# Filler matmuls that keep the tensor engine's clock up, placed in idle spots of the attention pipeline and before the expert phase

A Trainium2 kernel in raw Bass, reviewed for correctness before it was run.

## The reference

~~~python
import numpy as np
import jax
import jax.numpy as jnp
def _softmax(x, axis=-1):
    return jax.nn.softmax(x, axis=axis)
def _gelu(x):
    return jax.nn.gelu(x, approximate=True)
def _silu(x):
    return jax.nn.silu(x)
def _sigmoid(x):
    return jax.nn.sigmoid(x)
def _layernorm(x, axis=-1, eps=1e-05):
    m = jnp.mean(x, axis=axis, keepdims=True)
    v = jnp.var(x, axis=axis, keepdims=True)
    return (x - m) / jnp.sqrt(v + eps)
def _scatter_add(tgt, idx, src, axis=0):
    return tgt.at[idx].add(src)
def _segment_sum(src, seg, n):
    return jax.ops.segment_sum(src, seg, n)
kernel_name = 'mk_decoder_preln_d1_seqx_r4_0ad0e3'
def setup_inputs(seed: int=0):
    np.random.seed(seed)
    _w = jnp.asarray
    def _rec_inputs():
        import jax
        import jax.numpy as jnp
        _rk = jax.random.key(seed)
        x = -0.0002928 + 1 * jax.random.normal(jax.random.fold_in(_rk, 1), (8, 512, 256), jnp.float32)
        _lenS = 512 - jax.random.randint(jax.random.fold_in(_rk, 7), (8,), 0, max(1, 512 // 4) + 1, jnp.int32)
        _lenS2 = 512 - jax.random.randint(jax.random.fold_in(_rk, 8), (8,), 0, max(1, 512 // 4) + 1, jnp.int32)
        _ctx_512P = jax.random.normal(jax.random.fold_in(_rk, 11), (8, 16, 128), jnp.float32)
        _ctx_512c = jax.random.dirichlet(jax.random.fold_in(_rk, 511), 0.3 * jnp.ones((16,), jnp.float32), (8, 512))
        _ctx_512t = jnp.einsum('bsk,bkd->bsd', _ctx_512c, _ctx_512P)
        _ctx_512t = _ctx_512t * jax.lax.rsqrt(jnp.mean(jnp.square(_ctx_512t)) + 1e-12) * 0.953939
        ctx_512 = 0.00222621 + 0.99962 * (_ctx_512t + 0.3 * jax.random.normal(jax.random.fold_in(_rk, 611), (8, 512, 128), jnp.float32))
        return (x, ctx_512)
    x, ctx_512 = _rec_inputs()
    def _L0_attn_setup():
        import jax, jax.numpy as jnp
        import numpy as np
        D_MODEL = 256
        N_HEADS = 16
        HEAD_DIM = D_MODEL // N_HEADS
        ROPE_BASE = 10000.0
        def _rope_cos_sin(seq_len, dtype):
            half = HEAD_DIM // 2
            theta = 1.0 / ROPE_BASE ** (jnp.arange(half, dtype=jnp.float32) / half)
            freqs = jnp.arange(seq_len, dtype=jnp.float32)[:, None] * theta[None, :]
            cos = jnp.repeat(jnp.cos(freqs), 2, axis=-1).astype(dtype)
            sin = jnp.repeat(jnp.sin(freqs), 2, axis=-1).astype(dtype)
            return (cos[None, None, :, :], sin[None, None, :, :])
        def _rotate_half(x):
            x_even = x[..., ::2]
            x_odd = x[..., 1::2]
            return jnp.stack((-x_odd, x_even), axis=-1).reshape(x.shape)
        key = jax.random.key(seed)
        k1, k2, k3, k4, k5 = jax.random.split(key, 5)
        bsz, seq_len = (4, 512)
        s = 1.0 / np.sqrt(D_MODEL)
        return {'x': jax.random.normal(k1, (bsz, seq_len, D_MODEL), dtype=jnp.float32), 'W_qkv': jax.random.uniform(k2, (3 * D_MODEL, D_MODEL), minval=-s, maxval=s, dtype=jnp.float32), 'b_qkv': jax.random.uniform(k3, (3 * D_MODEL,), minval=-s, maxval=s, dtype=jnp.float32), 'W_out': jax.random.uniform(k4, (D_MODEL, D_MODEL), minval=-s, maxval=s, dtype=jnp.float32), 'b_out': jax.random.uniform(k5, (D_MODEL,), minval=-s, maxval=s, dtype=jnp.float32)}
    _L0_attn_all = _L0_attn_setup()
    _L0_attn_in = {k: v for k, v in _L0_attn_all.items() if k in ('W_qkv', 'b_qkv', 'W_out', 'b_out')}
    del _L0_attn_all
    def _L0_xattn_setup():
        import jax, jax.numpy as jnp
        import numpy as np
        B, T, TC, C, CC, H = (2, 512, 128, 256, 128, 16)
        D = C // H
        def _heads(t):
            b, l, _ = t.shape
            return t.reshape(b, l, H, D).transpose(0, 2, 1, 3)
        key = jax.random.key(seed)
        ks = jax.random.split(key, 18)
        w = lambda k, i, o: jax.random.normal(k, (i, o), jnp.float32) / np.sqrt(i).astype(np.float32)
        return {'x': jax.random.normal(ks[0], (B, T, C), jnp.float32), 'cross_input': jax.random.normal(ks[1], (B, TC, CC), jnp.float32), 'Wk': w(ks[2], C, C), 'bk': jnp.zeros((C,), jnp.float32), 'Wq': w(ks[3], C, C), 'bq': jnp.zeros((C,), jnp.float32), 'Wv': w(ks[4], C, C), 'bv': jnp.zeros((C,), jnp.float32), 'Wck': w(ks[5], CC, C), 'bck': jnp.zeros((C,), jnp.float32), 'Wcq': w(ks[6], C, C), 'bcq': jnp.zeros((C,), jnp.float32), 'Wcv': w(ks[7], CC, C), 'bcv': jnp.zeros((C,), jnp.float32), 'Wp': w(ks[8], C, C), 'bp': jnp.zeros((C,), jnp.float32)}
    _L0_xattn_all = _L0_xattn_setup()
    _L0_xattn_in = {k: v for k, v in _L0_xattn_all.items() if k in ('Wk', 'bk', 'Wq', 'bq', 'Wv', 'bv', 'Wck', 'bck', 'Wcq', 'bcq', 'Wcv', 'bcv', 'Wp', 'bp')}
    del _L0_xattn_all
    def _L0_ffn_setup():
        import jax, jax.numpy as jnp
        import numpy as np
        key = jax.random.key(seed)
        k1, k2, k3, k4 = jax.random.split(key, 4)
        B, T, M = (4, 512, 256)
        E, F = (16, 1024)
        x = jax.random.normal(k1, (B, T, M), dtype=jnp.float32) * 0.02
        Wg = jax.random.normal(k2, (M, E), dtype=jnp.float32) * 0.02
        w1 = jax.random.normal(k3, (E, M, F), dtype=jnp.float32) * 0.02
        w2 = jax.random.normal(k4, (E, F, M), dtype=jnp.float32) * 0.02
        return {'x': x, 'Wg': Wg, 'w1': w1, 'w2': w2}
    _L0_ffn_all = _L0_ffn_setup()
    _L0_ffn_in = {k: v for k, v in _L0_ffn_all.items() if k in ('Wg', 'w1', 'w2')}
    del _L0_ffn_all
    return {'x': x, 'ctx_512': ctx_512, 'L0_attn_W_qkv': _L0_attn_in['W_qkv'], 'L0_attn_b_qkv': _L0_attn_in['b_qkv'], 'L0_attn_W_out': _L0_attn_in['W_out'], 'L0_attn_b_out': _L0_attn_in['b_out'], 'L0_xattn_Wk': _L0_xattn_in['Wk'], 'L0_xattn_bk': _L0_xattn_in['bk'], 'L0_xattn_Wq': _L0_xattn_in['Wq'], 'L0_xattn_bq': _L0_xattn_in['bq'], 'L0_xattn_Wv': _L0_xattn_in['Wv'], 'L0_xattn_bv': _L0_xattn_in['bv'], 'L0_xattn_Wck': _L0_xattn_in['Wck'], 'L0_xattn_bck': _L0_xattn_in['bck'], 'L0_xattn_Wcq': _L0_xattn_in['Wcq'], 'L0_xattn_bcq': _L0_xattn_in['bcq'], 'L0_xattn_Wcv': _L0_xattn_in['Wcv'], 'L0_xattn_bcv': _L0_xattn_in['bcv'], 'L0_xattn_Wp': _L0_xattn_in['Wp'], 'L0_xattn_bp': _L0_xattn_in['bp'], 'L0_ffn_Wg': _L0_ffn_in['Wg'], 'L0_ffn_w1': _L0_ffn_in['w1'], 'L0_ffn_w2': _L0_ffn_in['w2']}
def reference(x, ctx_512, L0_attn_W_qkv, L0_attn_b_qkv, L0_attn_W_out, L0_attn_b_out, L0_xattn_Wk, L0_xattn_bk, L0_xattn_Wq, L0_xattn_bq, L0_xattn_Wv, L0_xattn_bv, L0_xattn_Wck, L0_xattn_bck, L0_xattn_Wcq, L0_xattn_bcq, L0_xattn_Wcv, L0_xattn_bcv, L0_xattn_Wp, L0_xattn_bp, L0_ffn_Wg, L0_ffn_w1, L0_ffn_w2):
    import jax
    import jax.numpy as jnp
    def _L0_attn_ref(x, W_qkv, b_qkv, W_out, b_out):
        import jax, jax.numpy as jnp
        import numpy as np
        D_MODEL = 256
        N_HEADS = 16
        HEAD_DIM = D_MODEL // N_HEADS
        ROPE_BASE = 10000.0
        def _rope_cos_sin(seq_len, dtype):
            half = HEAD_DIM // 2
            theta = 1.0 / ROPE_BASE ** (jnp.arange(half, dtype=jnp.float32) / half)
            freqs = jnp.arange(seq_len, dtype=jnp.float32)[:, None] * theta[None, :]
            cos = jnp.repeat(jnp.cos(freqs), 2, axis=-1).astype(dtype)
            sin = jnp.repeat(jnp.sin(freqs), 2, axis=-1).astype(dtype)
            return (cos[None, None, :, :], sin[None, None, :, :])
        def _rotate_half(x):
            x_even = x[..., ::2]
            x_odd = x[..., 1::2]
            return jnp.stack((-x_odd, x_even), axis=-1).reshape(x.shape)
        bsz, seq_len, _ = x.shape
        qkv = x @ W_qkv.T + b_qkv
        qkv = qkv.reshape(bsz, seq_len, 3, N_HEADS, HEAD_DIM)
        q = jnp.transpose(qkv[:, :, 0], (0, 2, 1, 3))
        k = jnp.transpose(qkv[:, :, 1], (0, 2, 1, 3))
        v = jnp.transpose(qkv[:, :, 2], (0, 2, 1, 3))
        cos, sin = _rope_cos_sin(seq_len, x.dtype)
        q = q * cos + _rotate_half(q) * sin
        k = k * cos + _rotate_half(k) * sin
        attn = jnp.einsum('bhqd,bhkd->bhqk', q, k) / jnp.sqrt(jnp.asarray(HEAD_DIM, x.dtype))
        attn = jax.nn.softmax(attn, axis=-1)
        out = jnp.einsum('bhqk,bhkd->bhqd', attn, v)
        out = jnp.transpose(out, (0, 2, 1, 3)).reshape(bsz, seq_len, D_MODEL)
        return out @ W_out.T + b_out
    def _L0_xattn_ref(x, cross_input, Wk, bk, Wq, bq, Wv, bv, Wck, bck, Wcq, bcq, Wcv, bcv, Wp, bp):
        import jax, jax.numpy as jnp
        import numpy as np
        B, T, TC, C, CC, H = (2, 512, 128, 256, 128, 16)
        D = C // H
        def _heads(t):
            b, l, _ = t.shape
            return t.reshape(b, l, H, D).transpose(0, 2, 1, 3)
        scale = np.float32(1.0 / np.sqrt(D))
        q = _heads(x @ Wq + bq)
        k = _heads(x @ Wk + bk)
        v = _heads(x @ Wv + bv)
        att = jnp.einsum('bhqd,bhkd->bhqk', q, k) * scale
        causal = jnp.tril(jnp.ones((T, T), bool))
        att = jnp.where(causal[None, None], att, -jnp.inf)
        y = jnp.einsum('bhqk,bhkd->bhqd', jax.nn.softmax(att, axis=-1), v)
        qc = _heads(x @ Wcq + bcq)
        kc = _heads(cross_input @ Wck + bck)
        vc = _heads(cross_input @ Wcv + bcv)
        attc = jnp.einsum('bhqd,bhkd->bhqk', qc, kc) * scale
        y = y + jnp.einsum('bhqk,bhkd->bhqd', jax.nn.softmax(attc, axis=-1), vc)
        y = y.transpose(0, 2, 1, 3).reshape(x.shape[0], T, C)
        return y @ Wp + bp
    def _L0_ffn_ref(x, Wg, w1, w2):
        import jax, jax.numpy as jnp
        import numpy as np
        d = x.shape[-1]
        xr = x.reshape(-1, d)
        S = xr.shape[0]
        E = Wg.shape[1]
        C = (S + E - 1) // E
        gate = jax.nn.softmax(xr @ Wg, axis=-1)
        idx = jnp.argmax(gate, axis=1)
        gates_s = jnp.take_along_axis(gate, idx[:, None], axis=1)[:, 0]
        onehot = jax.nn.one_hot(idx, E, dtype=jnp.int32)
        loc = jnp.sum((jnp.cumsum(onehot, axis=0) - 1) * onehot, axis=1)
        valid = loc < C
        loc_pad = jnp.minimum(loc, C)
        dispatched = jnp.zeros((E, C + 1, d), dtype=x.dtype).at[idx, loc_pad].set(xr)
        dispatched = dispatched[:, :C]
        h = jax.nn.relu(jnp.einsum('ecm,emf->ecf', dispatched, w1))
        expert_out = jnp.einsum('ecf,efm->ecm', h, w2)
        gathered = expert_out[idx, jnp.minimum(loc, C - 1)]
        combined = gathered * (gates_s * valid.astype(x.dtype))[:, None]
        return combined.reshape(x.shape)
    x = x + _L0_attn_ref(_layernorm(x, axis=-1), L0_attn_W_qkv, L0_attn_b_qkv, L0_attn_W_out, L0_attn_b_out)
    x = x + _L0_xattn_ref(_layernorm(x, axis=-1), ctx_512, L0_xattn_Wk, L0_xattn_bk, L0_xattn_Wq, L0_xattn_bq, L0_xattn_Wv, L0_xattn_bv, L0_xattn_Wck, L0_xattn_bck, L0_xattn_Wcq, L0_xattn_bcq, L0_xattn_Wcv, L0_xattn_bcv, L0_xattn_Wp, L0_xattn_bp)
    x = x + _L0_ffn_ref(_layernorm(x, axis=-1), L0_ffn_Wg, L0_ffn_w1, L0_ffn_w2)
    return x
_drawn_inputs = setup_inputs
def setup_inputs(seed=0):
    import zlib
    import numpy as np
    out = dict(_drawn_inputs(seed))
    spreads = {'L0_xattn_bk': (0.0, 0.8),
     'L0_xattn_bq': (0.0, 0.62),
     'L0_xattn_bv': (0.0, 0.1),
     'L0_xattn_bck': (0.0, 0.8),
     'L0_xattn_bcq': (0.0, 0.405),
     'L0_xattn_bcv': (0.0, 0.1),
     'L0_xattn_bp': (0.0, 0.1)}
    factors = {'L0_ffn_Wg': 5.061, 'L0_ffn_w1': 5.865, 'L0_ffn_w2': 4.868}
    for name, (base, spread) in spreads.items():
        noise = np.random.default_rng([zlib.crc32(name.encode()), seed]).standard_normal(out[name].shape)
        drawn = base * np.exp(spread * noise) if base else spread * noise
        out[name] = jnp.asarray(drawn.astype(out[name].dtype))
    for name, factor in factors.items():
        out[name] = (out[name] * factor).astype(out[name].dtype)
    return out
~~~

## The kernel before

This version passed the check below.

Parts that the change does not touch are left out, as marked.

~~~python
from contextlib import ExitStack
import numpy as np
import concourse.bass as bass
from concourse import mybir
F32 = mybir.dt.float32
F16 = mybir.dt.float16
BF16 = mybir.dt.bfloat16
U32 = mybir.dt.uint32
ALU = mybir.AluOpType
ACT = mybir.ActivationFunctionType
AX_X = mybir.AxisListType.X
P = 128
NB, T, D, DC = 8, 512, 256, 128
H, HD = 16, 16
TT = T // P
FT = D // P
GH = 4
NG = H // GH
SLOTS = NG * TT * 2
S_UNITS = H * TT
RING_S = RING_K = 3
LEAD = 12
E, CAP, F = 16, NB * T // 16, 1024
FF = F // P
PART = 64
STACK = 3 * HD
MROWS = STACK + 2
PAIRS = H // 2
S_BANKS = ((1, 2), (0, 1), (2, 0)) * 10 + ((1, 2), (1, 0))
WSCALE = 16.0
MSCALE = 1024.0
SM_SCALE = HD ** -0.5
P_RING = 4
FILL_SLOTS = (18, 20, 22, 24, 26, 28)
PACKED = 16 * 2 * FT
NO_ROW = 65536
NEG = -1e30
LN_EPS = 1e-5
def q_from(kind, kt):
    return kt * P if kind == "B" else 0
class Body:
    def __init__(self, kind, prev, nxt, nx2, n, dn=0, route=False):
        self.kind, self.prev, self.nxt, self.nx2, self.route = kind, prev, nxt, nx2, route
        self.parity = n % 2
        self.fin = prev if prev in ("A", "C") else None
        self.attn_slot = 16 if kind else 7
        self.scatter_slots = (26, 27, 28, 28, 29, 30, 31, 31) if kind else (28,) * 8
        self.ln_slot, self.norm_slot = (5, 9) if nx2 == "B" else (2, 6)
        self.load_slots = (6, 7, 8, 9, 11, 12, 15, 16) if kind else (2, 2, 3, 3, 4, 4, 5, 5)
        self.n, self.dn = n, dn
        self.base, self.stride, self.i = {}, {}, 0
    def at(self, sem, k=0):
        return self.base[sem] + self.i * self.stride.get(sem, 0) + k if self.stride.get(sem, 0) \
            else self.base[sem] + k
    def batch(self, ahead=0):
        n = self.n + ahead
        if n < NB:
            return n + self.dn * self.i if self.dn else n
        b = (n - NB) // 2
        return b + (self.dn // 2) * self.i if self.dn else b
    def counts(self):
        c, run, prep, had = {}, self.kind is not None, self.nxt, self.prev is not None
        c["scores_q"] = c["max_done"] = (2 * (SLOTS - LEAD) if run else 0) + (2 * LEAD if prep else 0)
        groups = (3 if run else 0) + (1 if prep else 0)
        c["negmax_hi"] = c["negmax_rows"] = groups
        c["negmax_in_0"] = 32 * ((1 if run else 0) + (1 if prep else 0))
        c["negmax_in_1"] = 64 if run else 0
        c["scores_k"] = c["exp_done"] = 2 * SLOTS if run else 0
        c["av_done"] = self.av_count(SLOTS - 1)
        c["av_out"] = (3 if run else 0) + (1 if had else 0)
        c["packed_0"] = PACKED * 2 if run else 0
        c["packed_1"] = (PACKED if run else 0) + (PACKED if had else 0)
        c["recip_done"] = c["attn_mul"] = int(had)
        c["attn_hi"] = c["attn_out"] = int(self.fin is not None)
        c["recip_stored"] = 16 * int(had)
        c["recip_in"] = 16 * FT * int(had)
        c["attn_sum"] = int(self.prev == "C")
        c["jobs_done"] = len(self.jobs())
        ln = int(self.nx2 in ("A", "B"))
        rt = int(self.route)
        c["bn_done"] = c["ln_var"] = c["ln_rstd"] = c["ln_out"] = ln + rt
        c["ln_step"] = 3 * (ln + rt)
        c["x_bias"] = ln
# ... lines 84 to 93 left out
        c["v_out"] = 4 if prep else 0
        c["x_out"] = 2 if self.fin else 0
        c["zT_out"] = 2 * rt
        c["route_dve"] = ROUTE_STEPS * rt
        c["route_exp"] = c["onehot_out"] = c["index_out"] = c["gate_set"] = rt
        c["scattered"] = c["back_scattered"] = 16 * TT * rt
        c["back_set"] = rt
        c["x_stored"] = 16 * rt
        return c
    def av(self, t):
# ... lines 104 to 106 left out
        half = (t + 1) % 2
        unit = (t - 3 - half) % SLOTS
        first = q_from(kind, unit % 8 // 2)
        q0, q1 = max(first, half * T // 2), (half + 1) * T // 2
# ... lines 111 to 113 left out
    def jobs(self):
# ... lines 115 to 126 left out
        if self.fin:
            out += [(23 + (self.nx2 == "B"), "out", 0), (27, "out", 1)] if self.kind else [(8, "out", 0), (9, "out", 1)]
        if self.route:
            out += [(19, "zT", 0), (20, "zT", 1), (22, "logits", 0), (25, "count", 0)]
        return sorted(out, key=lambda j: j[0])
    def freed(self, idx):
# ... lines 133 to 137 left out
        if name == "negmax":
            return "negmax_rows", (j if j else 4) if self.kind else 1
        return {"xT": ("xT_lo", j + 1), "ctxT": ("ctxT_lo", 1), "zT": ("zT_out", j + 1), "v": ("v_out", 2 * j + 2),
                "out": ("x_out", j + 1), "logits": ("route_dve", 2),
                "count": ("route_dve", 12)}[name]
ROUTE_STEPS = 18
LOADS = [(qk, hh, rows, kept) for qk, halves in ((0, ((0, 0, 1), (1, 0, 2))), (1, ((0, 0, 2), (2, 1, 1))))
         for rows, kept in ((half[0], half[1:]) for half in halves) for hh in range(2)]
def plan():
    blocks = [
# ... lines 148 to 154 left out
        (1, [Body("C", "B", "B", "C", 9)]),
        (1, [b for n in range(10, 22, 2) for b in (Body("B", "C", "C", "B", n), Body("C", "B", "B", "C", n + 1, route=True))]),
        (1, [Body("B", "C", "C", None, 22)]),
        (1, [Body("C", "B", None, None, 23, route=True)]),
        (1, [Body(None, "C", None, None, 24, route=True)]),
    ]
    total = {}
    for times, bodies in blocks:
        cycle = {}
        for b in bodies:
            for s, k in b.counts().items():
                b.base[s] = total.get(s, 0) + cycle.get(s, 0)
                cycle[s] = cycle.get(s, 0) + k
        for b in bodies:
            b.stride = dict(cycle) if times > 1 else {}
        for s, k in cycle.items():
            total[s] = total.get(s, 0) + k * times
    return blocks, total
def stretches(eng, blocks):
    for times, bodies in blocks:
# ... lines 175 to 183 left out
def need(eng, sem, value):
    if not isinstance(value, int) or value > 0:
        eng.wait_ge(sem, value)
def build(nc, a):
    blocks, total = plan()
    ctx = ExitStack()
    with ctx:
        def sb(name, shape, dt):
            return ctx.enter_context(nc.sbuf_tensor(name, shape, dt))
        def sem(name):
            return ctx.enter_context(nc.semaphore(name))
        parts_dram = nc.dram_tensor("parts_scratch", [2, 2, 2, 2, HD, PAIRS * T], F16).ap()
        recip_dram = nc.dram_tensor("recip_scratch", [H, T], F32).ap()
        rows_dram = nc.dram_tensor("rows_scratch", [E * CAP, D], F32).ap()
        back_dram = nc.dram_tensor("back_scratch", [E * CAP, D + 2], F32).ap()
        psS = ctx.enter_context(nc.psum_tensor("psS", [P, RING_S, T], F32))
        psK = ctx.enter_context(nc.psum_tensor("psK", [P, RING_K, T], F32))
        psO = ctx.enter_context(nc.psum_tensor("psO", [P, T], F32))
        psM = ctx.enter_context(nc.psum_tensor("psM", [P, T], F32))
        X = sb("X", [P, NB, TT * D], F32)
# ... lines 204 to 206 left out
        V = sb("V", [P, 2, TT, H * 2 * HD], F32)
# ... lines 208 to 210 left out
        U = sb("U", [P, 2, T], F32)
# ... lines 212 to 215 left out
        attn = sb("attn", [P, 2, FT, T], F16)
        wo1 = sb("wo1", [P, 2, FT, D], F16)
        wx = sb("wx", [P, 4, 2, FT, D], F16)
        wc = sb("wc", [P, 2, 2, D], F16)
# ... lines 220 to 295 left out
        def s_unit(b, t, j):
            u = 2 * (t + LEAD) + j
            later = u >= S_UNITS
            return later, u % S_UNITS, 2 * t + j if b.kind else 2 * t + j - 2 * (SLOTS - LEAD)
        def pair_of(u):
            return u // 8, u % 8 // 2
# ... lines 302 to 304 left out
        def product(out, left, right, ks):
            steps = [(k, x, y) for k in ks for x, y in products]
            for k, x, y in steps:
                mm = nc.tensor.matmul(out, left(x, k), right(y, k), start=(k, x, y) == steps[0], stop=(k, x, y) == steps[-1])
            return mm
        def stack_of(parity, q_or_k):
# ... lines 311 to 328 left out
        def _(sp):
# ... lines 330 to 355 left out
            for b in stretches(sp, blocks):
                np_ = 1 - b.parity
                jobs = b.jobs()
                for t in range(SLOTS):
                    if b.n == -1 and t == 0:
                        load_weights()
# ... lines 362 to 370 left out
                    if 0 <= b.n <= 5 and t in FILL_SLOTS and 6 * b.n + FILL_SLOTS.index(t) < 33:
                        sp.wait_ge(s["av_done"], b.at("av_done", b.av_count(t)))
                        clear(6 * b.n + FILL_SLOTS.index(t))
                    if b.route and t == 14:
                        need(sp, s["x_out"], b.at("x_out", 2 if b.fin else 0))
                        gb = b.batch(-1) if b.kind is None else b.batch(-2)
                        sp.dma_start(a["out"][bass.ds(gb, 1)].rearrange("o (t p) d -> p (o t) d", p=P),
# ... lines 378 to 391 left out
                    if g is not None and t != 6:
# ... lines 393 to 395 left out
                        if mine and g == 0:
                            need(sp, s["attn_mul"], b.at("attn_mul", int(b.prev is not None)))
                        for ft in range(FT):
                            sp.dma_start(packed[2 * HD * g:2 * HD * (g + 1), ft, :],
# ... lines 400 to 402 left out
                    if t == 5 and b.prev:
                        sp.wait_ge(s["recip_done"], b.at("recip_done", 1))
                        sp.dma_start(recip_dram.rearrange("h (c t) -> (h c) t", c=8), recip[:, :]).then_inc(s["recip_stored"], 16)
                        sp.wait_ge(s["recip_stored"], b.at("recip_stored", 16))
                        for ft in range(FT):
                            sp.dma_start(recipB[:, ft, :],
                                         recip_dram.rearrange("(f h o) t -> f h o t", f=FT, o=1)[ft].to_broadcast([8, HD, T])
                                         ).then_inc(s["recip_in"], 16)
                    if b.nxt and t in b.load_slots:
                        sp.wait_ge(s["parts_stored"], b.at("parts_stored"))
# ... lines 413 to 433 left out
                                             parts[:, qk, ft, half, :]).then_inc(s["parts_stored"], 16)
                    if b.n == 23 and t == 16:
                        sp.wait_ge(rows_zero, 16 * 33)
                        for c in range(2):
                            sp.dma_start(w1_sb[c], a["L0_ffn_w1"][c].rearrange("(k p) f -> p k f", p=P)).then_inc(ew1_in[c], 16)
                            sp.dma_start(w2_sb[c], a["L0_ffn_w2"][c].rearrange("(k p) m -> p k m", p=P)).then_inc(ew2_in[c], 16)
            sp.wait_ge(s["scattered"], total["scattered"])
            def load_rows(e, c):
                sp.dma_start(rows_sb[c], rows_dram[bass.ds(e * CAP, CAP), :].rearrange("(s p) m -> p s m", p=P)
                             ).then_inc(rows_in[c], 16)
            for c in range(2):
                load_rows(c, c)
            with sp.Fori(0, E // 2 - 1) as i:
                for c in range(2):
                    need(sp, rowsT_done, i * 2 + c + 1)
                    load_rows(i * 2 + 2 + c, c)
                    need(sp, w1_lo, i * 2 + c + 1)
                    sp.dma_start(w1_sb[c], a["L0_ffn_w1"][bass.ds(i * 2 + 2 + c, 1)].rearrange("o (k p) f -> p (o k) f", p=P)
                                 ).then_inc(ew1_in[c], 16)
                    need(sp, w2_lo, i * 2 + c + 1)
                    sp.dma_start(w2_sb[c], a["L0_ffn_w2"][bass.ds(i * 2 + 2 + c, 1)].rearrange("o (k p) m -> p (o k) m", p=P)
                                 ).then_inc(ew2_in[c], 16)
            sp.wait_ge(s["x_stored"], total["x_stored"])
            for c in range(2):
                sp.wait_ge(put_done[c], 16 * E)
        @block.tensor
        def _(pe):
            pe.wait_ge(cst_in, 16)
            pe.wait_ge(wqkv_in, 16 * 8)
            for b in stretches(pe, blocks):
                np_ = 1 - b.parity
                if b.n == -1:
                    pe.wait_ge(cst_set, 15)
                if b.n == 0:
                    pe.wait_ge(v_ones, 2)
                    pe.wait_ge(w_lo, 5)
                jobs = b.jobs()
                for t in range(SLOTS):
                    av = b.av(t)
                    if av:
                        prev, unit, q0, q1, first = av
                        par = np_ if prev else b.parity
                        g, kt = unit // 8, unit % 8 // 2
                        if first:
                            need(pe, s["exp_done"], b.at("exp_done", 0 if prev else 2 * unit + 4))
                            if not prev and unit == 0:
                                pe.wait_ge(s["v_out"], b.at("v_out"))
                            if kt == 0:
                                need(pe, s["av_out"], b.at("av_out", int(b.prev is not None) + g))
                        for i in range(GH):
                            mm = nc.tensor.matmul(psO[32 * i:32 * i + 32, q0:q1], v_of(par)[:, kt, 2 * g + i % 2 + PAIRS * (i // 2), :],
                                                  probs[:, (unit + i % 2) % P_RING, i // 2, q0:q1],
                                                  start=kt == 0 and q0 == 0, stop=kt == TT - 1, skip_group_check=True)
                        mm.then_inc(s["av_done"], 1)
                    def maxima():
# ... lines 489 to 494 left out
                        if later and u == 0:
                            if b.n in (-1, 0):
                                pe.wait_ge(stack_set, 16 * 4)
                            pe.wait_ge(s["stack_in"], b.at("stack_in", 16 * len(LOADS)))
                        need(pe, s["max_done"], b.at("max_done", k - 1))
                        n = (qt + 1) * P if kind == "B" else T
                        banks = S_BANKS[u // 2]
                        for hh in range(2):
                            rows = slice(PART * hh, PART * hh + STACK)
                            mm = nc.tensor.matmul(psS[:, banks[hh], 0:n], stack_of(par, 0)[rows, hp, qt * P:(qt + 1) * P],
                                                  stack_of(par, 1)[rows, hp, 0:n], start=True, stop=kind != "B",
                                                  skip_group_check=kind == "B")
                            if kind != "B":
                                mm.then_inc(s["scores_q"], 1)
                        if kind == "B":
                            for hh in range(2):
                                rows = slice(PART * hh, PART * (hh + 1))
                                nc.tensor.matmul(psS[:, banks[hh], n - P:n], unit_a[rows, :], mask_q[rows, :], start=False,
                                                 stop=False, skip_group_check=True)
                            for hh in range(2):
                                rows = slice(PART * hh, PART * (hh + 1))
                                mm = nc.tensor.matmul(psS[:, banks[hh], n - PART:n], unit_b[rows, :], mask_q[rows, 0:PART],
                                                      start=False, stop=True, skip_group_check=True)
                                mm.then_inc(s["scores_q"], 1)
                    def exponents():
                        if not b.kind:
                            return
                        g, kt, w = t // 8, t % 8 // 2, 2 * t
                        if t % 8 == 0:
                            pe.wait_ge(s[f"negmax_in_{g % 2}"], b.at(f"negmax_in_{g % 2}", (0, 32, 32, 64)[g]))
                        need(pe, s["exp_done"], b.at("exp_done", w - 1))
                        q0 = q_from(b.kind, kt)
                        hp = 2 * g + t % 2
                        banks = S_BANKS[t]
                        for hh in range(2):
                            rows = slice(PART * hh, PART * hh + MROWS)
                            mm = nc.tensor.matmul(psK[:, banks[hh], q0:T], stack_of(b.parity, 1)[rows, hp, kt * P:(kt + 1) * P],
                                                  stack_of(b.parity, 0)[rows, hp, q0:T],
                                                  start=True, stop=b.kind != "B", skip_group_check=b.kind == "B")
                            if b.kind != "B":
                                mm.then_inc(s["scores_k"], 1)
                        if b.kind == "B":
                            for hh in range(2):
                                rows = slice(PART * hh, PART * (hh + 1))
                                nc.tensor.matmul(psK[:, banks[hh], q0:q0 + PART], unit_a[rows, :], mask_k[rows, PART:P], start=False,
                                                 stop=False, skip_group_check=True)
                            for hh in range(2):
                                rows = slice(PART * hh, PART * (hh + 1))
                                mm = nc.tensor.matmul(psK[:, banks[hh], q0:q0 + P], unit_b[rows, :], mask_k[rows, :], start=False,
                                                      stop=True, skip_group_check=True)
                                mm.then_inc(s["scores_k"], 1)
                    maxima()
                    exponents()
                    for idx, (slot, name, j) in enumerate(jobs):
                        if slot != t:
                            continue
                        freed = b.freed(idx - 1)
                        need(pe, s[freed[0]], b.at(*freed))
                        if name == "xT" or name == "zT":
                            route = name == "zT"
                            ln_no = int(b.nx2 in ("A", "B")) + 1 if route else 1
                            pe.wait_ge(s["ln_out"], b.at("ln_out", ln_no))
                            for tt in range(TT):
                                mm = nc.tensor.transpose(psM[:, tt * P:(tt + 1) * P], xn[:, tt, j * P:(j + 1) * P], ident)
                        elif name == "ctxT":
                            pe.wait_ge(s["ctx_in"], b.at("ctx_in", 16))
                            for tt in range(TT):
                                mm = nc.tensor.transpose(psM[:, tt * P:(tt + 1) * P], ctx_sb[:, tt, :], ident)
                        elif name == "proj":
                            ft, qk = j // 2, j % 2
                            if j == 0 and b.nx2 != "C":
                                pe.wait_ge(s["xT_lo"], b.at("xT_lo", 2))
                                if b.n < 0:
                                    pe.wait_ge(w_lo, 1)
                            if b.nx2 == "C" and qk == 1:
                                pe.wait_ge(s["ctxT_lo"], b.at("ctxT_lo", 1))
                                mm = product(psM[:, :], lambda x, k: wc[:, 0, x, ft * P:(ft + 1) * P],
                                             lambda y, k: ctxT[:, y, :], range(1))
                            else:
                                def w(x, k):
                                    if b.nx2 == "A":
                                        return wqkv[:, x, k, qk * D + ft * P:qk * D + (ft + 1) * P]
                                    return wx[:, 3 if b.nx2 == "C" else qk, x, k, ft * P:(ft + 1) * P]
                                mm = product(psM[:, :], w, lambda y, k: xT[:, y, k, :], range(FT))
# ... lines 579 to 589 left out
                        elif name == "negmax":
                            k = j if b.kind and j else (4 if b.kind else 1)
                            g = j if b.kind else 0
                            pe.wait_ge(s["max_done"], b.at("max_done", 2 * (8 * ((j or 4) - 1) + 4) if b.kind else 16))
                            mm = nc.tensor.transpose(psM[0:TT * GH, 0:P], negmax[:, g % 2, :], ident)
                        elif name == "out":
                            pe.wait_ge(s["attn_out"], b.at("attn_out", 1))
                            w = wo1 if b.fin == "A" else wp
                            for i in range(2):
                                tt = 2 * j + i
                                mm = product(psM[:, i * D:(i + 1) * D], lambda x, k: attn[:, x, k, tt * P:(tt + 1) * P],
                                             lambda y, k: w[:, y, k, :], range(FT))
                        elif name == "logits":
                            pe.wait_ge(s["zT_out"], b.at("zT_out", 2))
                            pe.wait_ge(w_in, 16 * 9)
                            for tt in range(TT):
                                for k in range(FT):
                                    mm = nc.tensor.matmul(psM[:, tt * E:(tt + 1) * E], zT[:, k, tt * P:(tt + 1) * P],
                                                          wg[:, k, :], start=k == 0, stop=k == FT - 1)
                        elif name == "count":
                            pe.wait_ge(s["onehot_out"], b.at("onehot_out", 1))
                            for tt in range(TT + 1):
                                for o in range(min(tt + 1, TT)):
                                    w = tri if o == tt else ones_bf[:, :]
                                    mm = nc.tensor.matmul(psM[:, tt * E:(tt + 1) * E], w, onehot[:, o * E:(o + 1) * E],
                                                          start=o == 0, stop=o == min(tt, TT - 1))
                        mm.then_inc(s["jobs_done"], 1)
            pe.wait_ge(s["route_dve"], total["route_dve"])
            pe.wait_ge(s["av_out"], total["av_out"])
            def transpose_rows(c, loaded, free):
                pe.wait_ge(rows_in[c], loaded)
                need(pe, rows_lo, free)
                for m in range(FT):
                    for st in range(2):
                        mm = nc.tensor.transpose(psR[c][:, m * CAP + st * P:m * CAP + (st + 1) * P],
                                                 rows_sb[c][:, st, m * P:(m + 1) * P], ident)
                mm.then_inc(rowsT_done, 1)
            def hidden(e, c):
                pe.wait_ge(w1_lo, e + 1)
                pe.wait_ge(rows_lo, e + 1)
                for f2 in range(FF // 2):
                    need(pe, hid_lo, e * 4 + f2 - 3)
                    for i in range(2):
                        f = 2 * f2 + i
                        mm = product(psH[f2][:, i * CAP:(i + 1) * CAP], lambda x, k: w1_parts[c][:, x, k, f * P:(f + 1) * P],
                                     lambda y, k: rowsT[c][:, y, k, :], range(FT))
                    mm.then_inc(hid_done, 1)
            def output(e, c, free):
                pe.wait_ge(w2_lo, e + 1)
                pe.wait_ge(hid_lo, e * 4 + 4)
                need(pe, y_out, free)
                for st in range(2):
                    mm = product(psY[c][:, st * D:(st + 1) * D], lambda x, f: hT[c][:, x, f, st * P:(st + 1) * P],
                                 lambda y, f: w2_parts[c][:, y, f, :], range(FF))
                mm.then_inc(y_done, 1)
# ... lines 645 to 664 left out
        def _(act):
# ... lines 666 to 673 left out
            for b in stretches(act, blocks):
# ... lines 675 to 677 left out
                jobs = b.jobs()
                for t in range(SLOTS):
                    if b.n == -1 and t == 9:
                        act.wait_ge(w_in, 16 * 9)
                        for dst, src in to_split[1][0:4]:
                            nc.scalar.mul(dst, src, WSCALE).then_inc(w_hi, 1)
                    if b.fin and t == b.attn_slot:
                        act.wait_ge(*((s["attn_mul"], b.at("attn_mul", 1)) if b.fin == "A" else
                                      (s["attn_sum"], b.at("attn_sum", 1))))
                        need(act, s["x_out"], b.at("x_out"))
                        nc.scalar.copy(attn[:, 0, :, :], recipB[:, :, :]).then_inc(s["attn_hi"], 1)
                    if b.n == 24 and t == 3:
                        act.wait_ge(s["av_done"], total["av_done"])
                        act.wait_ge(s["x_stored"], b.at("x_stored"))
                        act.wait_ge(s["back_set"], b.at("back_set"))
# ... lines 693 to 706 left out
                    if b.kind:
# ... lines 708 to 710 left out
                        for i in range(2):
                            act.wait_ge(s["scores_k"], b.at("scores_k", 2 * t + i + 1))
                            nc.scalar.activation(probs[:, t % P_RING, i, q0:T], psK[:, S_BANKS[t][i], q0:T], ACT.Exp,
                                                 scale=SM_SCALE / (1 if b.kind == "A" else WSCALE ** 2)
                                                 ).then_inc(s["exp_done"], 1)
                    for idx, (slot, name, j) in enumerate(jobs):
                        if slot == t and name in ("xT", "zT", "ctxT", "proj", "negmax"):
                            act.wait_ge(s["jobs_done"], b.at("jobs_done", idx + 1))
                            if name == "xT":
                                need(act, s["v_out"], b.at("v_out"))
                                nc.scalar.copy(xT[:, 0, j, :], psM[:, :]).then_inc(s["xT_out"], 1)
                            elif name == "zT":
                                nc.scalar.copy(zT[:, j, :], psM[:, :]).then_inc(s["zT_out"], 1)
                            elif name == "ctxT":
                                nc.scalar.copy(ctxT[:, 0, :], psM[:, :]).then_inc(s["ctxT_out"], 1)
# ... lines 726 to 754 left out
            def relu_high(e, c, f2):
# ... lines 756 to 758 left out
                nc.scalar.activation(hT[c][:, 0, 2 * f2:2 * f2 + 2, :], psH[f2].rearrange("p (f s) -> p f s", f=2), ACT.Relu
                                     ).then_inc(hid_hi, 1)
            def step(e, c, loaded, ahead=True):
                relu_high(e, c, 0)
                if ahead:
# ... lines 764 to 780 left out
        def _(dve):
# ... lines 782 to 793 left out
            def layernorm(b, batch, t, first, k):
# ... lines 795 to 797 left out
                if t == first + 1:
# ... lines 799 to 811 left out
                    nc.vector.tensor_scalar(lnt[:, 6, :], lnt[:, 4, :], 1.0 / D, LN_EPS, ALU.mult, ALU.add
                                            ).then_inc(s["ln_var"], 1)
                if t in (first + 2, first + 3):
                    dve.wait_ge(s["ln_rstd"], b.at("ln_rstd", k))
                    need(dve, s["scattered"], b.at("scattered"))
                    need(dve, s["xT_out"], b.at("xT_out", 2 * (k - 1)))
# ... lines 818 to 822 left out
            for b in stretches(dve, blocks):
# ... lines 824 to 826 left out
                for t in range(SLOTS):
# ... lines 828 to 831 left out
                    for j in range(2):
# ... lines 833 to 842 left out
                        nc.vector.tensor_reduce(negmax[:, g % 2, at:at + 1], psS[:, S_BANKS[u // 2][j], 0:n], AX_X, ALU.max,
                                                negate=True).then_inc(s["max_done"], 1)
                    if t == 5 and b.prev:
                        dve.wait_ge(s["packed_0"], b.at("packed_0"))
                        dve.wait_ge(s["packed_1"], b.at("packed_1", PACKED))
                        need(dve, s["recip_stored"], b.at("recip_stored"))
                        nc.vector.reciprocal(recip[:, :], sums[:, :]).then_inc(s["recip_done"], 1)
                    if b.n == 24 and t == 5:
                        for c in range(2):
# ... lines 852 to 891 left out
                    for idx, (slot, name, j) in enumerate(jobs):
# ... lines 893 to 915 left out
                        elif name == "v":
                            dve.wait_ge(s["jobs_done"], done)
                            for i in range(2):
                                tt = 2 * j + i
# ... lines 920 to 924 left out
                        elif name == "out":
                            dve.wait_ge(s["jobs_done"], done)
                            need(dve, s["x_bias"], b.at("x_bias", 0))
                            xs = X[:, bass.ds(b.batch(-1), 1), 2 * j * D:2 * (j + 1) * D].rearrange("p o d -> p (o d)")
                            nc.vector.scalar_tensor_tensor(out=xs, in0=psM[:, :], scalar=1.0 / WSCALE, in1=xs,
                                                           op0=ALU.mult, op1=ALU.add).then_inc(s["x_out"], 1)
                    if b.route:
                        layernorm(b, b.batch(-1) if b.kind is None else b.batch(-2), t, 12, ln + 1)
# ... lines 933 to 958 left out
                        if t == 25:
# ... lines 960 to 973 left out
                            nc.vector.tensor_tensor(scatter_to[:, :], rs[:, 8, :], rs[:, 9, :], ALU.add
                                                    ).then_inc(s["index_out"], 1)
                            nc.vector.tensor_scalar(token_no, token_no, -float(T), None, ALU.add)
            def rows_low(e, c):
# ... lines 978 to 1015 left out
        def _(pool):
# ... lines 1017 to 1021 left out
            def rstd_of(b, k):
                need(pool, s["ln_var"], b.at("ln_var", k))
                nc.gpsimd.tensor_tensor(rstd[:, :], lnt[:, 6, :], minus_half[:, :], ALU.pow).then_inc(s["ln_rstd"], 1)
            for b in stretches(pool, blocks):
                jobs = b.jobs()
                ln = int(b.nx2 in ("A", "B"))
                for t in range(SLOTS):
# ... lines 1029 to 1037 left out
                    if t == b.norm_slot and b.prev:
                        pool.wait_ge(s["recip_in"], b.at("recip_in", 16 * FT))
                        pool.wait_ge(s["packed_0"], b.at("packed_0"))
                        pool.wait_ge(s["packed_1"], b.at("packed_1", PACKED))
                        nc.gpsimd.tensor_tensor(attn_b if b.prev == "B" else recipB[:, :, :], packed[:, :, :],
                                                recipB[:, :, :], ALU.mult).then_inc(s["attn_mul"], 1)
                        if b.prev == "C":
                            pool.wait_ge(s["attn_mul"], b.at("attn_mul", 1))
                            nc.gpsimd.tensor_tensor(recipB[:, :, :], attn_b, recipB[:, :, :], ALU.add
                                                    ).then_inc(s["attn_sum"], 1)
                    if b.fin and t == b.attn_slot + int(b.kind is not None):
                        pool.wait_ge(s["attn_hi"], b.at("attn_hi", 1))
                        nc.gpsimd.tensor_tensor(attn[:, 1, :, :], recipB[:, :, :], attn[:, 0, :, :], ALU.subtract
                                                ).then_inc(s["attn_out"], 1)
# ... lines 1052 to 1078 left out
                    if b.route and t == b.scatter_slots[0]:
                        pool.wait_ge(s["index_out"], b.at("index_out", 1))
                        nc.gpsimd.tensor_tensor(back[:, :, D], rs[:, 3, :], gate_scale[:, :], ALU.mult).then_inc(s["gate_set"], 1)
                        pool.wait_ge(rows_zero, 16 * 33)
                        pool.wait_ge(s["gate_set"], b.at("gate_set", 1))
                    if b.route:
                        for part in [i for i, slot in enumerate(b.scatter_slots) if slot == t]:
# ... lines 1086 to 1090 left out
                            nc.gpsimd.indirect_dma_start(
                                out=to[:, :], out_offset=bass.IndirectOffsetOnAxis(ap=scatter_to[:, tt:tt + 1], axis=0),
                                in_=rows[:, tt, :], in_offset=None, bounds_check=E * CAP - 1, oob_is_err=False
                            ).then_inc(done, 16)
            out_rows_dram = a["out"].rearrange("n t d -> (n t) d")
            def load_back(e):
                nc.gpsimd.dma_start(back_sb[e % 2], back_dram[e * CAP:(e + 1) * CAP, :].rearrange("(s p) m -> p s m", p=P)
                                    ).then_inc(back_in[e % 2], 16)
            pool.wait_ge(s["back_scattered"], total["back_scattered"])
            pool.wait_ge(s["av_out"], total["av_out"])
            for e in range(2):
                load_back(e)
            pool.wait_ge(s["x_stored"], total["x_stored"])
            for e in range(E):
                c = e % 2
# ... lines 1106 to 1113 left out
def _constants():
# ... lines 1115 to 1119 left out
    number = np.tile(np.arange(E, dtype=np.float32), (P, TT))
# ... lines 1121 to 1128 left out
def kernel(**inputs):
# ... lines 1130 to 1144 left out
    for name, v in arrays.items():
        feed[f"in_{name}_dram"] = v
        aps[name] = nc.dram_tensor(f"in_{name}_dram", v.shape, _mybir.dt.from_np(v.dtype), kind="ExternalInput").ap()
    aps["out"] = nc.dram_tensor("out_0_dram", (NB, T, D), _mybir.dt.from_np(_np.dtype("float32")), kind="ExternalOutput").ap()
# ... lines 1149 to 1152 left out
~~~

## The change

The change fills spots where the tensor engine would idle with matmuls whose results nobody reads, so that its activity-gated clock stays at full rate for the real work. In the attention bodies the filler goes to the score bank that the current slot does not use, or to the bank about to be overwritten at slot 0. In the last body, where attention scores are finished, it goes to bank 0 of `psS` and is paced by the semaphores of the normalisation, layernorm, routing and scatter chain. The operand is `wo1`, a resident weight, and no semaphore count changes.

~~~diff
--- before.py
+++ after.py
@@ -32,8 +32,11 @@
 SM_SCALE = HD ** -0.5
 P_RING = 4
 FILL_SLOTS = (18, 20, 22, 24, 26, 28)
 PACKED = 16 * 2 * FT
+WARM_JOB = {"A": {5: 4, 6: 3}}
+WARM_END = {"AA": {30: 4}, "AB": {6: 3, 7: 5}, "BB": {6: 3, 7: 4, 8: 2}, "C": {15: 4, 16: 2, 24: 5, 28: 2, 29: 4}}
+WARM_ROWS = 6
 NO_ROW = 65536
 NEG = -1e30
 LN_EPS = 1e-5
 def q_from(kind, kt):
@@ -46,8 +49,11 @@
         self.attn_slot = 16 if kind else 7
         self.scatter_slots = (26, 27, 28, 28, 29, 30, 31, 31) if kind else (28,) * 8
         self.ln_slot, self.norm_slot = (5, 9) if nx2 == "B" else (2, 6)
         self.load_slots = (6, 7, 8, 9, 11, 12, 15, 16) if kind else (2, 2, 3, 3, 4, 4, 5, 5)
+        self.warm_job = WARM_JOB.get(nx2, {}) if kind == "A" else {}
+        self.warm_end = WARM_END.get(kind if route else (kind or "") + (nx2 or ""), {})
+        self.warm_rows = WARM_ROWS if kind == "A" else 0
         self.n, self.dn = n, dn
         self.base, self.stride, self.i = {}, {}, 0
     def at(self, sem, k=0):
         return self.base[sem] + self.i * self.stride.get(sem, 0) + k if self.stride.get(sem, 0) \
@@ -457,8 +463,25 @@
             for c in range(2):
                 sp.wait_ge(put_done[c], 16 * E)
         @block.tensor
         def _(pe):
+            def keep_warm(out, n):
+                for _ in range(n):
+                    nc.tensor.matmul(out, wo1[:, 0, 0, 0:P], wo1[:, 0, :, :], start=True, stop=True, skip_group_check=True)
+            def keep_last(b, name, j):
+                if (name, j) == ("out", 0):
+                    pe.wait_ge(s["max_done"], total["max_done"])
+                    for done, k, n in (("recip_done", 1, 6), ("recip_stored", 16, 8), ("recip_in", 16 * FT, 12), ("attn_mul", 1, 8),
+                                       ("attn_sum", 1, 4), ("attn_hi", 1, 8)):
+                        pe.wait_ge(s[done], b.at(done, k))
+                        keep_warm(psS[:, 0, :], n)
+                if (name, j) == ("zT", 0):
+                    for done, k, n in (("x_out", 2, 6), ("ln_var", 1, 4), ("ln_rstd", 1, 7)):
+                        pe.wait_ge(s[done], b.at(done, k))
+                        keep_warm(psS[:, 0, :], n)
+            def spare_bank(b, t):
+                need(pe, s["exp_done"], b.at("exp_done", 2 * t))
+                return psK[:, 3 - sum(S_BANKS[t]), :]
             pe.wait_ge(cst_in, 16)
             pe.wait_ge(wqkv_in, 16 * 8)
             for b in stretches(pe, blocks):
                 np_ = 1 - b.parity
@@ -519,14 +542,16 @@
                     def exponents():
                         if not b.kind:
                             return
                         g, kt, w = t // 8, t % 8 // 2, 2 * t
+                        banks = S_BANKS[t]
+                        need(pe, s["exp_done"], b.at("exp_done", w - 1))
+                        if t == 0:
+                            keep_warm(psK[:, banks[0], :], b.warm_rows)
                         if t % 8 == 0:
                             pe.wait_ge(s[f"negmax_in_{g % 2}"], b.at(f"negmax_in_{g % 2}", (0, 32, 32, 64)[g]))
-                        need(pe, s["exp_done"], b.at("exp_done", w - 1))
                         q0 = q_from(b.kind, kt)
                         hp = 2 * g + t % 2
-                        banks = S_BANKS[t]
                         for hh in range(2):
                             rows = slice(PART * hh, PART * hh + MROWS)
                             mm = nc.tensor.matmul(psK[:, banks[hh], q0:T], stack_of(b.parity, 1)[rows, hp, kt * P:(kt + 1) * P],
                                                   stack_of(b.parity, 0)[rows, hp, q0:T],
@@ -544,11 +569,15 @@
                                                       stop=True, skip_group_check=True)
                                 mm.then_inc(s["scores_k"], 1)
                     maxima()
                     exponents()
+                    if t in b.warm_job:
+                        keep_warm(spare_bank(b, t), b.warm_job[t])
                     for idx, (slot, name, j) in enumerate(jobs):
                         if slot != t:
                             continue
+                        if b.n == 24:
+                            keep_last(b, name, j)
                         freed = b.freed(idx - 1)
                         need(pe, s[freed[0]], b.at(*freed))
                         if name == "xT" or name == "zT":
                             route = name == "zT"
@@ -613,8 +642,16 @@
                                     w = tri if o == tt else ones_bf[:, :]
                                     mm = nc.tensor.matmul(psM[:, tt * E:(tt + 1) * E], w, onehot[:, o * E:(o + 1) * E],
                                                           start=o == 0, stop=o == min(tt, TT - 1))
                         mm.then_inc(s["jobs_done"], 1)
+                    if t in b.warm_end:
+                        keep_warm(spare_bank(b, t), b.warm_end[t])
+                    if b.n == 24 and t == SLOTS - 1:
+                        pe.wait_ge(s["index_out"], b.at("index_out", 1))
+                        keep_warm(psS[:, 0, :], 20)
+                        for k in range(1, TT + 1):
+                            pe.wait_ge(s["scattered"], b.at("scattered", 16 * k))
+                            keep_warm(psS[:, 0, :], 4 if k < TT else 8)
             pe.wait_ge(s["route_dve"], total["route_dve"])
             pe.wait_ge(s["av_out"], total["av_out"])
             def transpose_rows(c, loaded, free):
                 pe.wait_ge(rows_in[c], loaded)
~~~

## The check

The check is the build for the chip, then a run in the instruction-level simulator with its race detector on. The run must end, and the outputs must be finite and agree with the reference within bounds. The ways it can end:

A. it passes
B. a data race: two accesses to the same memory (SBUF, PSUM or DRAM) that nothing orders, a PSUM bank conflict among them
C. a semaphore race: a wait that different increments can meet, or an increment or clear that is not ordered with a wait and can change what the wait sees
D. deadlock or hang: instructions wait on each other for ever, whether the build finds the cycle, the simulator stops, or the run times out
E. NaN or inf turns up in an output or on the way
F. wrong values: finite, but they differ from the reference by more than the check allows
G. a read of memory that was never written or still holds another tile's data, or an access out of bounds
H. the build refuses the kernel: no space, an operand or instruction that the hardware rules do not allow, or a check of the builder such as low-precision accumulation
I. the chip stops the program with an error

## The review, before the run

**Spare bank in `psK`.** Slot t uses `S_BANKS[t]`, so `3 - sum(S_BANKS[t])` is the third bank.
- That bank's last reader is an Exp of slot t-1 or earlier. `spare_bank` waits for `exp_done` at base + 2t, which covers every Exp before slot t.
- Example t=30: the banks are (1,2), so the spare is 0. Its last reader is slot 29, i=1, which is count 60 = 2·30. Slot 31 then overwrites bank 0 with `start=True`.
- Example t=6: the banks are (1,2) and the spare is 0. It was last read as slot 5, i=1, which is count 12. Safe.
- The slot's own two Exps touch the other two banks, so there is no bank collision.

**Slot 0 filler.** `keep_warm(psK[:, banks[0], :], b.warm_rows)` writes bank 1.
- The `exp_done` wait at base-1 is moved ahead of it. Slot 31 uses (1,0), so base-1 covers its i=0 read of bank 1.
- For n=0 the value is -1 and `need` skips it; the bank is unused then.
- Moving this wait before `negmax_in` only swaps two waits on PE and creates no cycle.

**Deadlock at `spare_bank`.** `exponents()` already waited for 2t-1. ACT is therefore past the first Exp of slot t-1, and the second needs only `scores_k`, which PE has already issued.

**Accumulation state.** The Trainium skill's PSUM page says a starting matmul clears the written-bits of its whole bank. The filler hits only banks with no open group. `psO` and `psM` are separate banks. The next real score matmul uses `start=True`. For kind B the Exp reads only `q0:T`, which that matmul rewrites.

**Operand `wo1`.** The first filler is in body 0, after `pe.wait_ge(w_lo, 5)`. The count fits one split for `wqkv` plus the four of `to_split[1][0:4]`. The later `out` job reads `wo1` with no other visible weight wait. Later reuse of `wo1`'s storage is not visible. A [128,2,256] moving operand gives 512 columns, exactly one bank.

**Key lookup.** Routed C bodies give "C". The last body gives `None`, so it has no `warm_end`. Unrouted C bodies give a two-letter key that is absent. The prologue cannot reach the spare bank unless its `nx2` is "C", which is not expected.

**Last body, `psS` bank 0.** The only reader is the max reduction. `pe.wait_ge(s["max_done"], total["max_done"])` covers all of them, and body 24 issues no maxima. Later expert matmuls that reuse the bank follow in PE order.

**Waits in `keep_last`.**
- `recip_done` 1, `recip_stored` 16, `recip_in` 32, `attn_mul` 1, `attn_sum` 1 and `attn_hi` 1 equal body 24's counts (prev is "C").
- All precede `attn_out`, which PE already waited for.
- `x_out` 2, `ln_var` 1 and `ln_rstd` 1 precede `ln_out`.
- `index_out` and `scattered` precede the row loads PE needs next. No new cycle.

**Least trusted place.** `pe.wait_ge(s["scattered"], b.at("scattered", 16 * k))` waits at 16, 32 and 48 on a semaphore shared by four scatters.
- The Trainium skill's DMA page warns that two in-flight DMAs on one semaphore let a partial count be met by a mix of increments.
- If Pool issues all four without waiting, this is a semaphore race, although no data depends on it.
- If each scatter waits for the one before, each threshold has one meaning.
- The issuing lines before `indirect_dma_start` are not shown. The scatters target the same `to[:, :]`, and the kernel elsewhere splits semaphores by parity (`packed_0`/`packed_1`, `back_in[e % 2]`). Serialised scatters are the likelier reading.

**Numerics.** No filler result is ever read, so values are unchanged.

Chances: A 76%, B 5%, C 10%, D 2%, E 1%, F 1%, G 2%, H 3%, I 0%.

Forecast: A

## The result

The version failed with a semaphore race.

~~~text
SemaphoreRace: PE (I-15176) waits for semaphore $149 scattered >= 464, which can be met by Pool (I-26490) (incremented it to 464) and also by Pool (I-26499) (incremented it to 512): on hardware the wait may pass after either.
~~~

## The repair

A later version passed the same check. Against the failing version:

~~~diff
--- before.py
+++ after.py
@@ -642,21 +642,20 @@
                                     w = tri if o == tt else ones_bf[:, :]
                                     mm = nc.tensor.matmul(psM[:, tt * E:(tt + 1) * E], w, onehot[:, o * E:(o + 1) * E],
                                                           start=o == 0, stop=o == min(tt, TT - 1))
                         mm.then_inc(s["jobs_done"], 1)
                     if t in b.warm_end:
                         keep_warm(spare_bank(b, t), b.warm_end[t])
                     if b.n == 24 and t == SLOTS - 1:
                         pe.wait_ge(s["index_out"], b.at("index_out", 1))
                         keep_warm(psS[:, 0, :], 20)
-                        for k in range(1, TT + 1):
-                            pe.wait_ge(s["scattered"], b.at("scattered", 16 * k))
-                            keep_warm(psS[:, 0, :], 4 if k < TT else 8)
+                        pe.wait_ge(s["scattered"], total["scattered"])
+                        keep_warm(psS[:, 0, :], 8)
             pe.wait_ge(s["route_dve"], total["route_dve"])
             pe.wait_ge(s["av_out"], total["av_out"])
             def transpose_rows(c, loaded, free):
                 pe.wait_ge(rows_in[c], loaded)
                 need(pe, rows_lo, free)
                 for m in range(FT):
                     for st in range(2):
                         mm = nc.tensor.transpose(psR[c][:, m * CAP + st * P:m * CAP + (st + 1) * P],
                                                  rows_sb[c][:, st, m * P:(m + 1) * P], ident)
~~~

## Why

The fault is in the last body, in the loop that paces filler matmuls by single scatters:

`for k in range(1, TT + 1):`
`pe.wait_ge(s["scattered"], b.at("scattered", 16 * k))`

**The numbers.** `counts()` gives `c["scattered"] = c["back_scattered"] = 16 * TT * rt`. With `TT` = 4 that is 64 per routed body.

The visible part of `plan()` has eight routed bodies: six C bodies from `range(10, 22, 2)`, body 23 and body 24. The total is 512, so body 24 starts from 448. The four waits ask for 464, 480, 496 and 512.

The tool names the wait for 464, which is k = 1. It says that this wait can be met by a Pool instruction that took the semaphore to 464, and also by one that took it to 512. These are the first and the last of the body's four increments, in the order in which the simulator applied them.

**Why both can meet it.** Body 24 has `kind` None, so its `scatter_slots` are `(28,) * 8`. All eight parts come in one slot, and four of them add 16 each to `scattered`.

The message shows that nothing orders the first of these four completions before the last, so 464 is not tied to one scatter. Either may be the one that brings the count to 464. A wait at 464 therefore says that 16 increments have arrived, not which scatter has landed. By the same arithmetic 480 and 496 are also ambiguous. The tool reported only the first. At 512 there is no ambiguity, because that value needs every increment.

**The repair.** The loop becomes one `pe.wait_ge(s["scattered"], total["scattered"])` followed by `keep_warm(psS[:, 0, :], 8)`. For body 24 `total["scattered"]` is 512, the same value as the old k = 4 wait. The removed waits at 464, 480 and 496 are the cure. The ambiguous waits are gone, so nothing is merely hidden from the detector.

The price is that the three batches of four filler matmuls disappear. In slot 31 filler now runs after `index_out` and again only when all the scatters that count on `scattered` have landed. Whether the tensor engine's clock drops in that gap is not run.

**Lines that have nothing to do with it.** The spelling `total[...]` in place of `b.at("scattered", 64)` changes nothing, since both are 512. The `index_out` wait and its 20 matmuls are kept unchanged. So are `spare_bank`, `warm_job`, `warm_end`, the slot-0 filler, the moved `exp_done` wait and `keep_last`. The passing version contains all of them.

**What stays open.** The lines just before `indirect_dma_start` are left out. They may hold other waits, but by the message none that orders the first increment before the last is issued. Keeping the stepwise pacing with a separate semaphore for each scatter would be another cure. It is not run.

## On a chip

Probably no wrong result on a chip. The DMA page of the Trainium skill says that increments of two in-flight DMAs on one semaphore can mix, so the wait at 464 could really pass before any one scatter has fully landed. By the code, though, these waits release only filler matmuls from `wo1` into `psS` bank 0, and the row loads on SP wait for `total["scattered"]`, so only the timing of the filler would move.

## The review in hindsight

The review found the right line, called it the least trusted place, worked out the mechanism, and then forecast A with C at 10%. The step that went wrong is "Serialised scatters are the likelier reading." Serialisation was inferred from a shared target `to[:, :]` and from parity-split semaphores elsewhere. No printed line showed a wait between scatters.

The visible code pointed the other way. `scatter_slots` for the last body is `(28,) * 8`, so all the parts are issued in a single slot. Every visible wait on this semaphore in the version before the change asks for a whole number of bodies: `need(dve, s["scattered"], b.at("scattered"))` and `sp.wait_ge(s["scattered"], total["scattered"])`. Such waits give no sign that the scatters are serialised within a group. Among the printed lines, the change was the first to ask for a partial count.

The parity-split semaphores say nothing about `scattered`, which all four scatters of a body increment. The remark that no data depends on the wait was correct, but the check looks at what can meet a wait, not at what the wait protects.

The clearances of the filler banks, the `keep_last` waits and the accumulation state held: the passing version keeps all of them.

## What to carry to other kernels

When a change adds a wait at an intermediate value of a semaphore that several DMAs increment, look for a wait that holds each DMA until the one before has completed; issue in order on one queue is not such a wait. If nothing orders the DMAs among themselves, only the count that needs every outstanding increment has a single meaning. Compare the new threshold with the values that the existing waits use: if those are all group totals, a partial count is a new claim about order. A wait that guards no data, such as one that paces filler work, can fail the semaphore check just the same.
